# A change to a kernel

A Trainium2 kernel in raw Bass. Each change is traced through the code before it is run; then its result is given, and at the end why.

## The inputs

From the reference program:

~~~python
kernel_name = 'mk_conv_attn_hybrid_d2_conv_nchw384_987a26'
~~~

The reference program's inputs, by name, type and shape:

~~~text
x: float32 [4, 384, 32, 32]
L0_conv_w_qkv: float32 [384, 1152]
L0_conv_w_proj: float32 [384, 384]
L0_conv_b_proj: float32 [384]
L0_conv_table_q: float32 [8, 225, 48]
L0_conv_table_k: float32 [8, 225, 48]
L0_conv_table_v: float32 [8, 225, 48]
L1_attn_mem: float32 [64, 384]
L1_attn_qkv_w: float32 [384, 1152]
L1_attn_qkv_b: float32 [1152]
L1_attn_proj_w: float32 [384, 384]
L1_attn_proj_b: float32 [384]
L1_ffn_gate_w: float32 [384, 4]
L1_ffn_gate_b: float32 [4]
L1_ffn_w1: float32 [4, 384, 1536]
L1_ffn_b1: float32 [4, 1536]
L1_ffn_w2: float32 [4, 1536, 384]
L1_ffn_b2: float32 [4, 384]
~~~

## The kernel

This version passes the check below. Parts that the changes do not touch are left out, as marked.

~~~python
from contextlib import ExitStack
# ... lines 2 to 7 stand in the diff
P = 128
B, C, HH, WW = 4, 384, 32, 32
N = HH * WW
T = B * N
CT = C // P
HEADS = 8
HD = C // HEADS
SPAN = 15
MAXD = 7
# ... lines 17 to 26 left out
EXPERTS = 4
HID = 4 * C
HT = HID // P
MASKED = -1.0e30
class Scope:
# ... lines 32 to 37 left out
    def sb(self, name, shape, dt=F32):
        return self.ctx.enter_context(self.nc.sbuf_tensor(name, shape, dt))
    def ps(self, name, shape, dt=F32):
        return self.ctx.enter_context(self.nc.psum_tensor(name, shape, dt))
    def sem(self, name):
        s = self.ctx.enter_context(self.nc.semaphore(name))
        self.sems.append(s)
        return s
    def clear(self):
        for s in self.sems:
            self.nc.gpsimd.sem_clear(s)
        self.nc.all_engine_barrier()
def norm_qkv(nc, x, w_qkv, tv, mhalf, qs, ks, vs, tve):
    with Scope(nc) as s:
# ... lines 52 to 59 left out
        rstd = s.sb("rstd", [P, B])
# ... lines 61 to 64 left out
        x_in = [s.sem(f"x_in{b}") for b in range(B)]
        w_in = s.sem("w_in")
        grp_step = s.sem("grp_step")
        stat_step = s.sem("stat_step")
        sums = s.sem("sums")
# ... lines 70 to 76 left out
        powed = s.sem("powed0")
        NB = T // 512
# ... lines 79 to 107 left out
            def _(pool):
                pool.memset(grp[:], 1.0 / GROUP).then_inc(grp_step, 1)
                g3 = grp[:].rearrange("p (g r) -> p g r", r=4)
                pool.wait_ge(grp_step, 1)
                pool.affine_select(out=g3, in_=g3, compare_op=ALU.is_ge, fill=0.0, base=0,
                                   pattern=[[-4, 32], [0, 4]], channel_multiplier=1).then_inc(grp_step, 1)
                pool.wait_ge(grp_step, 2)
                pool.affine_select(out=g3, in_=g3, compare_op=ALU.is_ge, fill=0.0, base=3,
                                   pattern=[[4, 32], [0, 4]], channel_multiplier=-1).then_inc(grp_step, 1)
                pool.wait_ge(stat_step, 3 * CT * B + 5)
                pool.tensor_tensor(rstd[:], rstd[:], mhalf[:, 0:B], ALU.pow).then_inc(powed, 1)
# ... lines 119 to 212 left out
def bias_tables(nc, tkq, qs, ks, us, ws):
    with Scope(nc) as s:
# ... lines 215 to 231 left out
            def _(dve):
                dve.memset(qk[:].rearrange("p a b y x -> p (a b y x)"), 0.0)
                dve.memset(win[:].rearrange("p a x e -> p (a x e)"), 0.0)
# ... lines 235 to 249 left out
        with nc.Fori(0, HEADS) as h:
            with nc.Block() as block:
# ... lines 252 to 273 left out
                def _(dve):
                    dve.wait_ge(tab_in, 16)
                    for a, fac in ((0, 1.0), (1, SCALE)):
                        dve.tensor_scalar(ext[0:HD, a, :, lo:lo + SPAN], tab[:, a], fac, None, ALU.mult).then_inc(extended, 1)
                        dve.tensor_scalar(ext[0:HD, a, :, 0:lo], tab[:, a, :, 0:1].broadcast_to([HD, SPAN, lo]),
                                          fac, None, ALU.mult).then_inc(extended, 1)
                        dve.tensor_scalar(ext[0:HD, a, :, lo + SPAN:EXT],
                                          tab[:, a, :, SPAN - 1:SPAN].broadcast_to([HD, SPAN, EXT - lo - SPAN]),
                                          fac, None, ALU.mult).then_inc(extended, 1)
                    evac(dve, 1)
                @block.gpsimd
                def _(pool):
                    pool.wait_ge(extended, 6)
                    for u, (which, c) in enumerate(UNITS):
                        if u >= 2:
                            pool.wait_ge(prod, (u - 1) * 8)
                        rows = CH_ROWS[c]
                        src = ext[:, which, c * 4:c * 4 + rows, 0:WW]
                        src = bass.AP(tensor=src.tensor, offset=src.offset,
                                      ap=[list(src.ap[0]), [1, WW], [EXT, rows], [1, WW]])
                        dst = win[0:HD, u % 2, :, 0:rows * WW].rearrange("d x (r e) -> d x r e", r=rows)
                        pool.tensor_copy(dst, src).then_inc(windows, 1)
                @block.scalar
                def _(act):
                    evac(act, 0)
                @block.tensor
                def _(pe):
# ... lines 301 to 316 left out
def attention(nc, ident, qs, ks, vs, us, ws, tve, os_):
# ... lines 318 to 321 left out
    with Scope(nc) as s:
# ... lines 323 to 325 left out
        wt = s.sb("wt", [P, SPAN * HH, WW])
# ... lines 327 to 334 left out
        strip_lo = s.sb("strip_lo", [P, HH - 4, WW])
        strip_hi = s.sb("strip_hi", [P, HH - 5, WW])
# ... lines 337 to 339 left out
        ps = s.ps("ps_s", [P, 2, 2, 512])
        ptp = s.ps("ptp", [P, 2, 4, P])
        rtp = s.ps("rtp", [P, 4, P])
# ... lines 343 to 349 stand in the diff
        bias_step = s.sem("bias_step")
        exped = s.sem("exped")
        norm_step = s.sem("norm_step")
        normed = s.sem("normed2")
        turned = s.sem("turned")
# ... lines 355 to 359 left out
        o_out = s.sem("o_out")
        with nc.Block() as block:
            @block.vector
            def _(dve):
                dve.memset(kk[:].rearrange("p b n -> p (b n)"), 0.0)
                dve.memset(qg[:].rearrange("p a b n -> p (a b n)"), 0.0)
                dve.memset(pr[:].rearrange("p a y x -> p (a y x)"), 0.0)
                for i in range(HH - 4):
                    k = max(0, i - (HH - 8))
                    dve.tensor_copy(strip_lo[:, i, :], ident[:, k * 32:(k + 1) * 32])
                for i in range(HH - 5):
                    k = min(i, 2)
                    dve.tensor_copy(strip_hi[:, i, :], ident[:, k * 32:(k + 1) * 32])
# ... lines 373 to 381 left out
        NSP = [len(spans(y)) for y in range(HH)]
        with nc.Fori(0, HEADS) as h:
            with nc.Block() as block:
                @block.sync
                def _(sp):
                    def group(g):
                        if g >= 2:
                            sp.wait_ge(scored, GR * (g - 1))
                        sp.dma_start(qg[0:HD, g % 2], qs[bass.ds(h, 1)].rearrange("h d (b n) -> (h d) b n", b=B)[
                            :, :, g * GR * WW:(g + 1) * GR * WW]).then_inc(grp_in[g % 2], 16)
                        sp.dma_start(ug[:, g % 2, 0:3], us[bass.ds(h, 1), g, :, 0:3, :].rearrange("h p c f -> (h p) c f")
                                     ).then_inc(grp_in[g % 2], 16)
                        sp.dma_start(ug[0:96, g % 2, 3], us[bass.ds(h, 1), g, 0:96, 3, :].rearrange("h p f -> (h p) f")
                                     ).then_inc(grp_in[g % 2], 16)
# ... lines 396 to 403 stand in the diff
                        for r in range(CH_ROWS[c]):
                            src = tve[bass.ds(h, 1), c * 4 + r].rearrange("h e d -> (h e) d")
                            sp.dma_start(tvx[r * 32:(r + 1) * 32, c], skewed(src)).then_inc(tv_in, 16)
                    def store(half):
                        sp.wait_ge(o_step, (half + 1) * 8)
                        sp.dma_start(os_[bass.ds(h * HD, HD)].rearrange("c (b n) -> c b n", b=B)[
                            :, :, half * HALF * WW:(half + 1) * HALF * WW],
                            oh[:].rearrange("d b y x -> d b (y x)")).then_inc(o_out, 16)
# ... lines 412 to 416 left out
                    sp.wait_ge(o_out, 32)
                @block.tensor
                def _(pe):
                    def scores(y):
# ... lines 421 to 448 left out
                    def turn(y):
                        pe.wait_ge(normed, y + 1)
                        for i in range(2):
# ... lines 452 to 457 left out
                            mm.then_inc(turned, 1)
# ... lines 459 to 468 left out
                    def values(g, n):
                        pe.wait_ge(pt_copied, 2 * GR * (g + 1))
                        if g == 0:
                            pe.wait_ge(v_in, 16)
# ... lines 473 to 478 left out
                    def table_values(half, n):
                        pe.wait_ge(rt_copied, HALF * (half + 1))
                        if half == 0:
                            pe.wait_ge(tv_in, 16 * SPAN)
                        for q in range(4):
# ... lines 484 to 488 left out
                                    mov = rt[0:rows, c].rearrange("p y (b x) -> p y b x", b=B)[:, :, :, x]
                                    mm = pe.matmul(po[0:HD, i * 64:(i + 1) * 64], tvx[0:rows, c, WW - 1 - x, :], mov,
                                                   start=(c == 0), stop=(c == NCH - 1))
# ... lines 492 to 501 stand in the diff
                        if t == HALF:
                            table_values(0, n)
# ... lines 504 to 509 left out
                def _(dve):
                    def bias(y):
# ... lines 512 to 517 stand in the diff
                            else:
                                r0 = r * HH + a
                                tabl = wt[:, r0:r0 + (b - a - 1) * (HH + 1) + 1:HH + 1, :]
                            if i:
                                dve.wait_ge(bias_step, sum(k - 1 for k in NSP[:y]) + i)
                            ins = dve.tensor_tensor_reduce(
                                pr[:, y % 2, PADR + a:PADR + b, :],
                                ps[:, y % 2].rearrange("p a f -> p (a f)")[:, a * 32:b * 32].rearrange("p (y x) -> p y x", x=WW),
                                tabl, -1.0, nmax[:, y % 2, i - 1:i] if i else BIG, ALU.add, ALU.min,
                                nmax[:, y % 2, i:i + 1])
                            ins.then_inc(biased if i == NSP[y] - 1 else bias_step, 1)
                    def normalise(y):
                        dve.wait_ge(exped, y + 1)
                        dve.reciprocal(rinv[:, y % 2:y % 2 + 1], rsum[:, y % 2:y % 2 + 1]).then_inc(norm_step, 1)
                        dve.wait_ge(norm_step, 2 * y + 1)
                        dve.tensor_scalar(pr[:, y % 2, PADR:PADR + HH, :], pr[:, y % 2, PADR:PADR + HH, :],
                                          rinv[:, y % 2:y % 2 + 1], None, ALU.mult).then_inc(norm_step, 1)
# ... lines 535 to 542 left out
                    def out_values(g, n):
                        dve.wait_ge(vprod, n + 1)
                        if g == NG // 2:
                            dve.wait_ge(o_out, 16)
# ... lines 547 to 549 left out
                    def out_table(n):
                        for q in range(4):
                            dve.wait_ge(vprod, n + q + 1)
                            dve.wait_ge(o_step, n + q)
# ... lines 554 to 573 stand in the diff
                def _(act):
                    for y in range(HH + 1):
                        if y < HH:
# ... lines 577 to 579 left out
                            act.activation(pr[:, y % 2, PADR:PADR + HH, :], pr[:, y % 2, PADR:PADR + HH, :], ACT.Exp,
                                           bias=nmax[:, y % 2, NSP[y] - 1:NSP[y]], scale=-1.0,
# ... lines 582 to 585 left out
                        for i in range(2):
                            act.wait_ge(turned, 2 * t + i + 1)
                            act.activation(pt[:, i * 4:(i + 1) * 4, t % GR, :], ptp[:, i], ACT.Copy).then_inc(pt_copied, 1)
                        act.wait_ge(turned_rel, t + 1)
                        act.activation(rt[:, 0:3, t % HALF, :], rtp[:, 0:3], ACT.Copy)
                        act.activation(rt[0:96, 3, t % HALF, :], rtp[0:96, 3], ACT.Copy).then_inc(rt_copied, 1)
# ... lines 592 to 594 left out
    return bass.AP(tensor=src.tensor, offset=src.offset, ap=[[row, WW], [row, WW], [1, HD]])
def layer_norm(dve, step, n, powed, m, x, bst, bmv, rstd, xn):
    dve.bn_stats(bst, x).then_inc(step, 1)
    dve.wait_ge(step, n + 1)
    dve.bn_aggr(bmv, bst).then_inc(step, 1)
    dve.wait_ge(step, n + 2)
    dve.tensor_scalar(rstd, bmv[:, 1:2], 1e-5, None, ALU.add).then_inc(step, 1)
    dve.wait_ge(powed, m + 1)
    dve.tensor_scalar(xn, x, bmv[:, 0:1], rstd, ALU.subtract, ALU.mult).then_inc(step, 1)
def window(nc, xt, w_proj0, b_proj0, mem_t, mem, qkv_w, qkv_b, qkb, proj_w, proj_b, ident, mhalf, os_, x2):
    NT = N // P
    KEYS = MEM + WIN + P
    with Scope(nc) as s:
# ... lines 608 to 617 left out
        xn = s.sb("xn", [P, 2, C])
        xnt = s.sb("xnt", [P, CT, N])
        bst = s.sb("bst", [P, 6])
        rstd = s.sb("rstdw", [P, 1])
        powed = s.sem("powedw")
        bmv = s.sb("bmv", [P, 2])
# ... lines 624 to 638 left out
        ptr = s.ps("ptr", [P, 2, 4, P])
        wl = s.sem("wl")
# ... lines 641 to 662 left out
        with nc.Block() as block:
            @block.vector
            def _(dve):
                dve.memset(wqk[:].rearrange("p t a h e -> p (t a h e)"), 0.0).then_inc(zer, 1)
                dve.memset(kb[:].rearrange("p t h k -> p (t h k)"), 0.0).then_inc(zer, 1)
                dve.memset(vp[:].rearrange("p t c -> p (t c)"), 0.0).then_inc(zer, 1)
                dve.memset(qt[:].rearrange("p h n -> p (h n)"), 0.0)
                dve.wait_ge(wl, 16 * 20)
                dve.tensor_scalar(bqk[:, 0], bqk[:, 0], SCALE, None, ALU.mult)
            @block.gpsimd
            def _(pool):
                pool.memset(mask[:].rearrange("p a k -> p (a k)"), 0.0).then_inc(msk, 1)
                pool.wait_ge(msk, 1)
                pool.affine_select(out=mask[:, 0, MEM:MEM + WIN], in_=mask[:, 0, MEM:MEM + WIN], compare_op=ALU.is_ge,
                                   fill=MASKED, base=0, pattern=[[1, WIN]], channel_multiplier=-1)
                pool.memset(mask[:, 1, MEM:MEM + WIN], MASKED)
                for a in range(2):
                    m = mask[:, a, MEM + WIN:KEYS]
                    pool.affine_select(out=m, in_=m, compare_op=ALU.is_ge, fill=MASKED, base=0,
                                       pattern=[[-1, P]], channel_multiplier=1).then_inc(msk, 1)
                    pool.wait_ge(msk, 2 + 2 * a)
                    pool.affine_select(out=m, in_=m, compare_op=ALU.is_ge, fill=MASKED, base=WIN,
# ... lines 685 to 691 stand in the diff
                load(wv[:], qkv_w[:, 2 * C:3 * C].rearrange("(t p) n -> p t n", p=P))
                load(wp1[:], proj_w.rearrange("(t p) n -> p t n", p=P))
                load(brow[:, 0], b_proj0.rearrange("(o n) -> o n", o=1).broadcast_to([P, C]))
                load(brow[:, 1], qkv_b[2 * C:3 * C].rearrange("(o n) -> o n", o=1).broadcast_to([P, C]))
                load(brow[:, 2], proj_b.rearrange("(o n) -> o n", o=1).broadcast_to([P, C]))
# ... lines 697 to 707 left out
                sp.wait_ge(wl, 16 * 20)
        with nc.Block() as block:
            @block.scalar
            def _(act):
                for t in range(4):
                    act.activation(kb[0:HD, 2 * t + 1, :, 0:MEM], kb[0:HD, 2 * t, :, 0:MEM], ACT.Copy)
                for t, u in ((1, 0), (3, 2), (5, 4)):
                    act.activation(vp[0:MEM, t], vp[0:MEM, u], ACT.Copy)
            @block.vector
            def _(dve):
                for t, u in ((6, 4), (7, 4)):
                    dve.tensor_copy(vp[0:MEM, t], vp[0:MEM, u])
        def turn_xn(pe, t):
# ... lines 721 to 723 left out
            for c in range(CT):
                mm = pe.matmul(ptr[:, t % 2, c, :], xn[:, t % 2, c * P:(c + 1) * P], ident[:], start=True, stop=True,
                               is_transpose=True)
# ... lines 727 to 764 left out
        with nc.Fori(0, B) as b:
            with nc.Block() as block:
# ... lines 767 to 781 left out
                def _(pool):
                    for t in range(NT):
                        pool.wait_ge(f_step, 6 * t + 5)
                        pool.tensor_tensor(rstd[:], rstd[:], mhalf[:, 0:1], ALU.pow).then_inc(powed, 1)
# ... lines 786 to 836 left out
                def _(dve):
# ... lines 838 to 872 left out
                    def finish(t):
# ... lines 874 to 879 left out
                        dve.tensor_tensor(yn[:].rearrange("p (h d) -> p h d", d=HD), pm[:, 0, 0:C].rearrange("p (h d) -> p h d", d=HD),
                                          rinv[:, t % 2].rearrange("p (h o) -> p h o", o=1).broadcast_to([P, HEADS, HD]),
                                          ALU.mult).then_inc(y_step, 1)
# ... lines 883 to 885 left out
                        dve.tensor_tensor(xo[:, t % 2], pm[:, 1, 0:C], x1[:, t], ALU.add).then_inc(x2_step, 1)
                        dve.wait_ge(x2_step, 2 * t + 2)
                        dve.tensor_tensor(xo[:, t % 2], xo[:, t % 2], brow[:, 2], ALU.add).then_inc(x2_added, 1)
                    for u in range(2 * NT + 1):
                        if u < 2 * NT:
                            t, q = divmod(u, 2)
                            for k in range(4):
# ... lines 893 to 895 left out
                                dve.tensor_tensor_reduce(pr[:, u % 2, k, :], psc[:, k // 2, k % 2, :], mask[:, 1 if t == 0 else 0],
                                                         -1.0, BIG, ALU.add, ALU.min, nmax[:, u % 2, k:k + 1]).then_inc(masked, 1)
# ... lines 898 to 900 left out
                def _(act):
                    for t in range(NT):
                        act.wait_ge(xn_turned, t + 1)
                        act.activation(xnt[:, :, t * P:(t + 1) * P], ptr[:, t % 2, 0:CT, :], ACT.Copy).then_inc(xnt_copied, 1)
                    j = 0
                    for a in range(2):
                        for hp in range(HEADS // 2):
                            for half in range(2):
                                act.wait_ge(qk_done, j + 1)
                                src = pqk[0:HD, j % 2, :]
                                h = 2 * hp
                                if a == 0:
                                    act.activation(qt[0:HD, h, half * 512:(half + 1) * 512], src, ACT.Identity, scale=SCALE,
                                                   bias=bqk[:, 0, h:h + 1]).then_inc(qk_act, 1)
                                else:
# ... lines 916 to 919 left out
                                    act.activation(kb[0:HD, half * 4:half * 4 + 4, h, MEM + WIN:KEYS], s4, ACT.Identity,
                                                   bias=bqk[:, 1, h:h + 1]).then_inc(qk_act, 1)
                                j += 1
                    def copies(u):
                        t, q = divmod(u, 2)
                        for i in range(2):
                            act.wait_ge(p_turned, 2 * u + u // 2 + i + 1)
                            act.activation(pt[:, i], ptr[:, i], ACT.Copy).then_inc(p_copied, 1)
                        if q == 1:
                            act.wait_ge(p_turned, 2 * u + u // 2 + 3)
                            act.activation(yt[:], ptr[:, 0, 0:CT], ACT.Copy).then_inc(y_copied, 1)
                    for u in range(2 * NT + 1):
                        if u < 2 * NT:
                            t, q = divmod(u, 2)
                            for k in range(4):
# ... lines 935 to 937 left out
                                act.activation(pr[:, u % 2, k, :], pr[:, u % 2, k, :], ACT.Exp, bias=nmax[:, u % 2, k:k + 1],
                                               scale=-1.0, accum_out=rsum[:, t % 2, q * 4 + k:q * 4 + k + 1]).then_inc(exped, 1)
# ... lines 940 to 1138 stand in the diff
    qs, ks = dram("qs", (HEADS, HD, T)), dram("ks", (HEADS, HD, T))
    vs = dram("vs", (P, T // P, C))
    tve = dram("tve", (HEADS, SPAN, EXT, HD))
    us = dram("us", (HEADS, 8, P, NCH, 512))
# ... lines 1143 to 1148 stand in the diff
        ident_step = s.sem("ident_step")
        with nc.Block() as block:
            @block.gpsimd
            def _(pool):
                pool.memset(mhalf[:], -0.5)
                pool.memset(ident[:], 1.0).then_inc(ident_step, 1)
                pool.wait_ge(ident_step, 1)
                pool.affine_select(out=ident[:], in_=ident[:], compare_op=ALU.is_equal, fill=0.0, base=0,
                                   pattern=[[-1, P]], channel_multiplier=1)
        norm_qkv(nc, a["x"], a["w_qkv"], a["tv"], mhalf, qs, ks, vs, tve)
        bias_tables(nc, a["tkq"], qs, ks, us, ws)
# ... lines 1160 to 1166 stand in the diff
    from concourse.bass_utils import run_bass_kernel_spmd
    i = {k: np.asarray(v) for k, v in inputs.items()}
    x = i["x"].reshape(B, C, N)
# ... lines 1170 to 1196 left out
~~~

## The check

Each version is built for the chip and then run in the instruction-level simulator with its race detector on. The run must end, and the outputs must be finite and agree with the reference within bounds. A version can fail by a data race, a semaphore race, a deadlock, NaN or inf, wrong values, a read of memory that it has not written, or a refusal by the build. The simulator fills memory that was never written with NaN and refuses most reads of bytes that still belong to an earlier tile.

## Change 1, to the kernel above

~~~diff
--- before.py
+++ after.py
@@ -2,6 +2,7 @@
 import concourse.bass as bass
 from concourse import mybir
 F32 = mybir.dt.float32
+F32R = mybir.dt.float32r
 ACT = mybir.ActivationFunctionType
 ALU = mybir.AluOpType
 AX_X = mybir.AxisListType.X
@@ -343,7 +344,9 @@
         po = s.ps("po", [P, 512])
         strips = s.sem("strips")
         pads = s.sem("pads")
-        k_in, v_in, tv_in, w_in = s.sem("k_in"), s.sem("v_in"), s.sem("tv_in"), s.sem("w_in2")
+        k_in, v_in, tv_in = s.sem("k_in"), s.sem("v_in"), s.sem("tv_in")
+        W_PARTS = [(7, 11), (11, 15), (6, 7), (5, 6), (3, 5), (0, 3)]
+        w_in = [s.sem(f"w_in_{a0}") for a0, a1 in W_PARTS]
         grp_in = [s.sem(f"grp_in{i}") for i in range(2)]
         scored = s.sem("scored")
         biased = s.sem("biased")
@@ -396,8 +399,10 @@
                     sp.dma_start(kk[0:HD].rearrange("d b n -> d (b n)"),
                                  ks[bass.ds(h, 1)].rearrange("h d n -> (h d) n")).then_inc(k_in, 16)
                     group(0)
-                    sp.dma_start(wt[:].rearrange("p r x -> p (r x)"),
-                                 ws[bass.ds(h, 1)].rearrange("h b x a f -> (h b x) (a f)")).then_inc(w_in, 16)
+                    for i, (a0, a1) in enumerate(W_PARTS):
+                        sp.dma_start(wt[:, a0 * HH:a1 * HH, :].rearrange("p r x -> p (r x)"),
+                                     ws[bass.ds(h, 1), :, :, a0:a1, :].rearrange("h b x a f -> (h b x) (a f)")
+                                     ).then_inc(w_in[i], 16)
                     group(1)
                     sp.dma_start(vh[:], vs[:, :, bass.ds(h * HD, HD)]).then_inc(v_in, 16)
                     for c in range(NCH):
@@ -492,10 +497,10 @@
                             mm.then_inc(vprod, 1)
                     pe.wait_ge(k_in, 16)
                     n = 0
-                    for y in range(HH + 1):
+                    for y in range(HH + 2):
                         if y < HH:
                             scores(y)
-                        t = y - 1
+                        t = y - 2
                         if t > 0 and t % GR == 0:
                             values(t // GR - 1, n)
                             n += 1
@@ -512,6 +517,9 @@
                         dve.wait_ge(scored, y + 1)
                         if y >= 2:
                             dve.wait_ge(turned_rel, y - 1)
+                        for i, (a0, a1) in enumerate(W_PARTS):
+                            if y == max(0, MAXD - a1 + 1):
+                                dve.wait_ge(w_in[i], 16)
                         for i, (a, b, r, row) in enumerate(spans(y)):
                             if r is None:
                                 tabl = wt[:, row * HH + a:row * HH + b, :]
@@ -554,20 +562,19 @@
                             o = oh[:, :, :, q * 8:(q + 1) * 8].rearrange("d b y x -> d x y b")
                             dve.tensor_tensor(o, po[0:HD].rearrange("d (x y b) -> d x y b", x=8, b=B), o,
                                               ALU.add).then_inc(o_step, 1)
-                    dve.wait_ge(w_in, 16)
                     n = 0
-                    for y in range(HH + 1):
-                        if y < HH:
-                            bias(y)
-                        t = y - 1
+                    for y in range(HH + 2):
+                        t = y - 2
                         if t > 0 and t % GR == 0:
                             out_values(t // GR - 1, n)
                             n += 1
                         if t == HALF:
                             out_table(n)
                             n += 4
-                        if t >= 0:
-                            normalise(t)
+                        if y < HH:
+                            bias(y)
+                        if 1 <= y <= HH:
+                            normalise(y - 1)
                     out_values(NG - 1, n)
                     out_table(n + 1)
                 @block.scalar
@@ -685,7 +692,6 @@
                                        pattern=[[1, P]], channel_multiplier=-1).then_inc(msk, 1)
             @block.sync
             def _(sp):
-                n = 0
                 def load(dst, src):
                     sp.dma_start(dst, src).then_inc(wl, 16)
                 load(wp0[:], w_proj0.rearrange("(t p) n -> p t n", p=P))
@@ -940,199 +946,313 @@
                         if u >= 1:
                             copies(u - 1)
             s.clear()
-def experts(nc, x2, gate_w, gate_b, w1, b1, w2, b2, ident, mhalf, out):
+def experts(nc, x2, gate_w, gate_b, w1, b1, w2, b2, ident, mhalf, xns, out):
     TB = 512
     TT = TB // P
+    NB = T // TB
+    NTT = T // P
+    HI, LO = 0, 1
+    PASSES = ((HI, HI), (HI, LO), (LO, HI))
+    RING = 3
+    LN_STEPS = 3 * TT + 1
     with Scope(nc) as s:
-        w1s = s.sb("w1s", [P, EXPERTS, CT, HID])
-        w2s = s.sb("w2s", [P, EXPERTS, HT, C])
+        acc = s.sb("acc", [P, NTT, C])
+        xb = s.sb("xb", [P, 2, 2, CT, TB], F32R)
+        wr = s.sb("wr", [P, 2, HT, 2 * CT, P], F32R)
+        stage = s.sb("stage", [P, RING, 2 * CT, P])
+        hs = s.sb("hs", [P, RING, TB])
+        hr = s.sb("hr", [P, 2, RING, TB], F32R)
+        xn = s.sb("xne", [P, 2, C])
+        xs = s.sb("xs", [P, 2, CT, TB])
         gw = s.sb("gw", [P, CT, EXPERTS])
         gb = s.sb("gb", [P, EXPERTS])
-        b1s = s.sb("b1s", [P, EXPERTS, HT])
-        b2s = s.sb("b2s", [EXPERTS, C])
+        b1e = s.sb("b1e", [P, HT])
+        b2e = s.sb("b2e", [P, C])
         tri = s.sb("tri", [P, EXPERTS, EXPERTS])
-        xr = s.sb("xr", [P, TT, C])
-        xn = s.sb("xne", [P, C])
-        xnt = s.sb("xnte", [P, CT, TB])
-        bst = s.sb("bste", [P, 6])
-        rstd = s.sb("rstde", [P, 1])
-        powed = s.sem("powede")
-        bmv = s.sb("bmve", [P, 2])
-        g = s.sb("g", [P, TT, EXPERTS])
-        red = s.sb("red", [P, TT])
-        lt = s.sb("lt", [P, TT, EXPERTS, EXPERTS])
-        eq = s.sb("eq", [P, TT, EXPERTS, EXPERTS])
-        gt = s.sb("gt", [EXPERTS, TT, P])
-        ht = s.sb("ht", [P, HT, TB])
-        pu = s.ps("pu", [P, 3, 512])
-        pd = s.ps("pd", [P, 3, 512])
-        ptr = s.ps("ptre", [P, 4, P])
+        bst = s.sb("bste", [P, TT, 6])
+        bmv = s.sb("bmve", [P, TT, 2])
+        rstd = s.sb("rstde", [P, TT])
+        g = s.sb("g", [P, NTT, EXPERTS])
+        ge = s.sb("ge", [P, NTT])
+        red = s.sb("red", [P, NTT])
+        lt = s.sb("lt", [P, NTT, EXPERTS, EXPERTS])
+        eq = s.sb("eq", [P, NTT, EXPERTS, EXPERTS])
+        pu = s.ps("pu", [P, RING, 512])
+        pd = s.ps("pd", [P, TT, 512])
         pgt = s.ps("pgt", [P, 512])
         wl = s.sem("wle")
         tri_step = s.sem("tri_step")
-        x_in = s.sem("x_in_e")
+        x_in = [s.sem(f"x_in_e{i}") for i in range(NB)]
         ln = s.sem("ln")
+        powed = s.sem("powede")
         turned = s.sem("turned_e")
         copied = s.sem("copied_e")
         g_done = s.sem("g_done")
         g_step = s.sem("g_step")
         g_exp = s.sem("g_exp")
-        gr_step = s.sem("gr_step")
-        gt_done = s.sem("gt_done")
-        gt_copied = s.sem("gt_copied")
+        xn_out = [s.sem(f"xn_out{i}") for i in range(2)]
+        w_in = [s.sem(f"w_in_e{i}") for i in range(RING)]
+        w_hi = s.sem("w_hi")
+        w_lo = s.sem("w_lo")
+        xs_in = [s.sem(f"xs_in{i}") for i in range(2)]
+        x_hi = s.sem("x_hi")
+        x_lo = s.sem("x_lo")
+        b_in = s.sem("b_in")
         up = s.sem("up")
         gelu = s.sem("gelu")
+        h_hi = s.sem("h_hi")
+        h_lo = s.sem("h_lo")
         down = s.sem("down")
+        ge_done = s.sem("ge_done")
         summed = s.sem("summed")
         o_out = s.sem("o_out_e")
         with nc.Block() as block:
             @block.sync
             def _(sp):
+                for i in range(NB):
+                    sp.dma_start(acc[:, i * TT:(i + 1) * TT], x2[i * TB:(i + 1) * TB, :].rearrange("(t p) c -> p t c", p=P)
+                                 ).then_inc(x_in[i], 16)
                 sp.dma_start(gw[:], gate_w.rearrange("(t p) n -> p t n", p=P)).then_inc(wl, 16)
                 sp.dma_start(gb[:], gate_b.rearrange("(o n) -> o n", o=1).broadcast_to([P, EXPERTS])).then_inc(wl, 16)
-                sp.dma_start(b1s[:], b1).then_inc(wl, 16)
-                sp.dma_start(b2s[:], b2).then_inc(wl, 16)
-                for e in range(EXPERTS):
-                    sp.dma_start(w1s[:, e], w1[e].rearrange("(t p) n -> p t n", p=P)).then_inc(wl, 16)
-                    sp.dma_start(w2s[:, e], w2[e].rearrange("(t p) n -> p t n", p=P)).then_inc(wl, 16)
-                sp.wait_ge(wl, 16 * (4 + 2 * EXPERTS))
+                for i in range(NB):
+                    sp.wait_ge(copied, TT * (i + 1))
+                    sp.dma_start(xns[i], xs[:, i % 2].rearrange("p t n -> p (t n)")).then_inc(xn_out[i % 2], 16)
+                for i in range(2):
+                    sp.wait_ge(xn_out[i], 16 * NB // 2)
             @block.gpsimd
             def _(pool):
                 pool.memset(tri[:].rearrange("p j e -> p (j e)"), 1.0).then_inc(tri_step, 1)
                 pool.wait_ge(tri_step, 1)
                 pool.affine_select(out=tri[:], in_=tri[:], compare_op=ALU.is_gt, fill=0.0, base=0,
-                                   pattern=[[-1, EXPERTS], [1, EXPERTS]], channel_multiplier=0)
-        with nc.Fori(0, T // TB) as blk:
+                                   pattern=[[-1, EXPERTS], [1, EXPERTS]], channel_multiplier=0).then_inc(tri_step, 1)
+                for i in range(NB):
+                    pool.wait_ge(ln, LN_STEPS * i + 2 * TT + 1)
+                    pool.tensor_tensor(rstd[:], rstd[:], mhalf[:, 0:TT], ALU.pow).then_inc(powed, 1)
+            @block.tensor
+            def _(pe):
+                def gates(t):
+                    pe.wait_ge(copied, t + 1)
+                    for c in range(CT):
+                        mm = pe.matmul(pgt[:, t * EXPERTS:(t + 1) * EXPERTS],
+                                       xs[:, t // TT % 2, c, t % TT * P:(t % TT + 1) * P], gw[:, c],
+                                       start=(c == 0), stop=(c == CT - 1), skip_group_check=True)
+                    mm.then_inc(g_done, 1)
+                pe.wait_ge(wl, 32)
+                for t in range(NTT):
+                    i, k = divmod(t, TT)
+                    pe.wait_ge(ln, LN_STEPS * i + 2 * TT + 1 + k + 1)
+                    if t >= 2:
+                        pe.wait_ge(copied, t - 1)
+                    for c in range(CT):
+                        mm = pe.matmul(pd[:, t % 2, c * P:(c + 1) * P], xn[:, t % 2, c * P:(c + 1) * P], ident[:],
+                                       start=True, stop=True, is_transpose=True)
+                    mm.then_inc(turned, 1)
+                    if t >= 1:
+                        gates(t - 1)
+                gates(NTT - 1)
+            @block.scalar
+            def _(act):
+                for t in range(NTT):
+                    i, k = divmod(t, TT)
+                    src = pd[:, t % 2, 0:C].rearrange("p (c n) -> p c n", c=CT)
+                    act.wait_ge(turned, t + 1)
+                    if i >= 2 and k == 0:
+                        act.wait_ge(xn_out[i % 2], 16 * (i // 2))
+                        act.wait_ge(g_done, TT * (i - 1))
+                    act.activation(xs[:, i % 2, :, k * P:(k + 1) * P], src, ACT.Copy).then_inc(copied, 1)
+                act.wait_ge(g_step, 3)
+                act.activation(g[:], g[:], ACT.Exp).then_inc(g_exp, 1)
+            @block.vector
+            def _(dve):
+                for i in range(NB):
+                    n = LN_STEPS * i
+                    dve.wait_ge(x_in[i], 16)
+                    for k in range(TT):
+                        dve.bn_stats(bst[:, k], acc[:, i * TT + k]).then_inc(ln, 1)
+                    for k in range(TT):
+                        dve.wait_ge(ln, n + k + 1)
+                        if k == 0 and i >= 1:
+                            dve.wait_ge(ln, n)
+                        dve.bn_aggr(bmv[:, k], bst[:, k]).then_inc(ln, 1)
+                    dve.wait_ge(ln, n + 2 * TT)
+                    dve.tensor_scalar(rstd[:], bmv[:, :, 1], 1e-5, None, ALU.add).then_inc(ln, 1)
+                    dve.wait_ge(powed, i + 1)
+                    for k in range(TT):
+                        t = i * TT + k
+                        if t >= 2:
+                            dve.wait_ge(turned, t - 1)
+                        dve.tensor_scalar(xn[:, t % 2], acc[:, t], bmv[:, k, 0:1], rstd[:, k:k + 1],
+                                          ALU.subtract, ALU.mult).then_inc(ln, 1)
+                n = [0]
+                def step(ins):
+                    ins.then_inc(g_step, 1)
+                    n[0] += 1
+                    dve.wait_ge(g_step, n[0])
+                def over(a, e):
+                    return a.rearrange("p (t o) -> p t o", o=1).broadcast_to([P, NTT, e])
+                FULL = [P, NTT, EXPERTS, EXPERTS]
+                dve.wait_ge(g_done, NTT)
+                scores = pgt[:, 0:NTT * EXPERTS].rearrange("p (t e) -> p t e", e=EXPERTS)
+                step(dve.tensor_tensor(g[:], scores, gb[:].rearrange("p (o e) -> p o e", o=1).broadcast_to([P, NTT, EXPERTS]),
+                                       ALU.add))
+                step(dve.tensor_reduce(red[:], g[:], AX_X, ALU.max))
+                step(dve.tensor_tensor(g[:], g[:], over(red[:], EXPERTS), ALU.subtract))
+                dve.wait_ge(g_exp, 1)
+                step(dve.tensor_reduce(red[:], g[:], AX_X, ALU.add))
+                step(dve.reciprocal(red[:], red[:]))
+                step(dve.tensor_tensor(g[:], g[:], over(red[:], EXPERTS), ALU.mult))
+                for_e = g[:].rearrange("p t (o e) -> p t o e", o=1).broadcast_to(FULL)
+                for_j = g[:].rearrange("p t (j o) -> p t j o", o=1).broadcast_to(FULL)
+                dve.wait_ge(tri_step, 2)
+                dve.tensor_tensor(lt[:], for_e, for_j, ALU.is_lt)
+                step(dve.tensor_tensor(eq[:], for_e, for_j, ALU.is_equal))
+                step(dve.tensor_tensor(eq[:], eq[:], tri[:].rearrange("p (o j) e -> p o j e", o=1).broadcast_to(FULL), ALU.mult))
+                step(dve.tensor_tensor(lt[:], lt[:], eq[:], ALU.add))
+                step(dve.tensor_reduce(eq[:, :, 0, :], lt[:].rearrange("p t j e -> p t e j"), AX_X, ALU.add))
+                step(dve.scalar_tensor_tensor(out=g[:], in0=eq[:, :, 0, :], scalar=1.5, in1=g[:], op0=ALU.is_lt, op1=ALU.mult))
+                step(dve.tensor_reduce(red[:], g[:], AX_X, ALU.add))
+                step(dve.tensor_scalar(red[:], red[:], 1e-9, None, ALU.add))
+                step(dve.reciprocal(red[:], red[:]))
+                step(dve.tensor_tensor(g[:], g[:], over(red[:], EXPERTS), ALU.mult))
+        NJ = NB * HT
+        LAG = 2
+        def expert(e, last):
             with nc.Block() as block:
                 @block.sync
                 def _(sp):
-                    sp.dma_start(xr[:], x2[bass.ds(blk * TB, TB), :].rearrange("(t p) c -> p t c", p=P)).then_inc(x_in, 16)
-                    sp.wait_ge(summed, TT * (1 + EXPERTS))
-                    sp.dma_start(out[bass.ds(blk * TB, TB), :].rearrange("(t p) c -> p t c", p=P), xr[:]).then_inc(o_out, 16)
-                    sp.wait_ge(o_out, 16)
+                    one = bass.ds(e, 1)
+                    def weights(m):
+                        if m >= RING:
+                            sp.wait_ge(w_lo, m - RING + 1)
+                        sp.dma_start(stage[:, m % RING, 0:CT], w1[one].rearrange("e (t p) n -> p (e t) n", p=P)[
+                            :, :, m * P:(m + 1) * P]).then_inc(w_in[m % RING], 16)
+                        sp.dma_start(stage[:, m % RING, CT:2 * CT].rearrange("p t n -> p (t n)"),
+                                     w2[one].rearrange("e k n -> (e k) n")[m * P:(m + 1) * P, :]).then_inc(w_in[m % RING], 16)
+                    def tokens(i):
+                        if i >= 2:
+                            sp.wait_ge(x_hi, i - 1)
+                            sp.wait_ge(x_lo, i - 1)
+                        sp.dma_start(xs[:, i % 2].rearrange("p t n -> p (t n)"), xns[i]).then_inc(xs_in[i % 2], 16)
+                    tokens(0)
+                    weights(0)
+                    weights(1)
+                    tokens(1)
+                    sp.dma_start(b1e[:], b1[:, one, :].rearrange("p e m -> p (e m)")).then_inc(b_in, 16)
+                    sp.dma_start(b2e[:], b2[one, :].broadcast_to([P, C])).then_inc(b_in, 16)
+                    for m in range(2, HT):
+                        weights(m)
+                    for i in range(2, NB):
+                        tokens(i)
+                    if last:
+                        for i in range(NB):
+                            sp.wait_ge(summed, 2 * TT * (i + 1))
+                            sp.dma_start(out[i * TB:(i + 1) * TB, :].rearrange("(t p) c -> p t c", p=P),
+                                         acc[:, i * TT:(i + 1) * TT]).then_inc(o_out, 16)
+                        sp.wait_ge(o_out, 16 * NB)
                 @block.gpsimd
                 def _(pool):
-                    for t in range(TT):
-                        pool.wait_ge(ln, 4 * t + 3)
-                        pool.tensor_tensor(rstd[:], rstd[:], mhalf[:, 0:1], ALU.pow).then_inc(powed, 1)
+                    def split_x(i):
+                        pool.wait_ge(x_hi, i + 1)
+                        pool.tensor_tensor(xb[:, i % 2, LO], xs[:, i % 2], xb[:, i % 2, HI].bitcast(F32),
+                                           ALU.subtract).then_inc(x_lo, 1)
+                    split_x(0)
+                    for m in range(HT):
+                        pool.wait_ge(w_hi, m + 1)
+                        pool.tensor_tensor(wr[:, LO, m], stage[:, m % RING], wr[:, HI, m].bitcast(F32),
+                                           ALU.subtract).then_inc(w_lo, 1)
+                    for i in range(1, NB):
+                        split_x(i)
                 @block.tensor
                 def _(pe):
-                    for t in range(TT):
-                        pe.wait_ge(ln, 4 * (t + 1))
-                        if t >= 1:
-                            pe.wait_ge(copied, t)
-                        for c in range(CT):
-                            mm = pe.matmul(ptr[:, c, :], xn[:, c * P:(c + 1) * P], ident[:], start=True, stop=True,
-                                           is_transpose=True)
-                        mm.then_inc(turned, 1)
-                    pe.wait_ge(copied, TT)
-                    for t in range(TT):
-                        for c in range(CT):
-                            mm = pe.matmul(pgt[:, t * EXPERTS:(t + 1) * EXPERTS], xnt[:, c, t * P:(t + 1) * P], gw[:, c],
-                                           start=(c == 0), stop=(c == CT - 1), skip_group_check=True)
-                    mm.then_inc(g_done, 1)
-                    j = d = 0
-                    for e in range(EXPERTS):
-                        for m in range(HT):
-                            if j >= 3:
-                                pe.wait_ge(gelu, j - 2)
+                    def first(j):
+                        i, m = divmod(j, HT)
+                        if m == 0:
+                            pe.wait_ge(x_lo, i + 1)
+                        if i == 0:
+                            pe.wait_ge(w_lo, m + 1)
+                        if j >= RING:
+                            pe.wait_ge(gelu, j - RING + 1)
+                        n = 0
+                        for a, b in PASSES:
                             for c in range(CT):
-                                mm = pe.matmul(pu[:, j % 3, :], w1s[:, e, c, m * P:(m + 1) * P], xnt[:, c, :],
-                                               start=(c == 0), stop=(c == CT - 1))
-                            mm.then_inc(up, 1)
-                            j += 1
-                        if e == 0:
-                            pe.wait_ge(g_step, 13)
-                            for t in range(TT):
-                                mm = pe.matmul(ptr[0:EXPERTS, t, :], g[:, t, :], ident[:], start=True, stop=True,
-                                               is_transpose=True)
-                            mm.then_inc(gt_done, 1)
-                            pe.wait_ge(gt_copied, 1)
-                            for t in range(TT):
-                                if d >= 3:
-                                    pe.wait_ge(summed, d - 2)
-                                pe.matmul(pd[:, d % 3, 0:C], gt[:, t, :], b2s[:], start=True, stop=True).then_inc(down, 1)
-                                d += 1
+                                mm = pe.matmul(pu[:, j % RING, :], wr[:, a, m, c, :], xb[:, i % 2, b, c, :],
+                                               start=(n == 0), stop=(n == 3 * CT - 1))
+                                n += 1
+                        mm.then_inc(up, 1)
+                    def second(j):
+                        i, m = divmod(j, HT)
+                        pe.wait_ge(h_lo, j + 1)
                         for t in range(TT):
-                            pe.wait_ge(summed, d - 2)
-                            for m in range(HT):
-                                if t == 0:
-                                    pe.wait_ge(gelu, e * HT + m + 1)
-                                mm = pe.matmul(pd[:, d % 3, 0:C], ht[:, m, t * P:(t + 1) * P], w2s[:, e, m],
-                                               start=(m == 0), stop=(m == HT - 1))
-                            mm.then_inc(down, 1)
-                            d += 1
+                            if m == 0 and i >= 1:
+                                pe.wait_ge(summed, 2 * TT * (i - 1) + TT + t + 1)
+                            for n, (a, b) in enumerate(PASSES):
+                                mm = pe.matmul(pd[:, t, 0:C], hr[:, a, j % RING, t * P:(t + 1) * P],
+                                               wr[:, b, m, CT:2 * CT, :],
+                                               start=(m == 0 and n == 0), stop=(m == HT - 1 and n == 2))
+                        mm.then_inc(down, 1)
+                    for j in range(NJ + LAG):
+                        if j < NJ:
+                            first(j)
+                        if j >= LAG:
+                            second(j - LAG)
                 @block.scalar
                 def _(act):
-                    for t in range(TT):
-                        act.wait_ge(turned, t + 1)
-                        act.activation(xnt[:, :, t * P:(t + 1) * P], ptr[:, 0:CT, :], ACT.Copy).then_inc(copied, 1)
-                    act.wait_ge(g_step, 3)
-                    act.activation(g[:], g[:], ACT.Exp).then_inc(g_exp, 1)
-                    j = 0
-                    for e in range(EXPERTS):
-                        for m in range(HT):
-                            act.wait_ge(up, j + 1)
-                            if e >= 1:
-                                act.wait_ge(down, TT * (e + 1))
-                            act.activation(ht[:, m, :], pu[:, j % 3, :], ACT.Gelu, bias=b1s[:, e, m:m + 1]).then_inc(gelu, 1)
-                            j += 1
-                        if e == 0:
-                            act.wait_ge(gt_done, 1)
-                            act.activation(gt[:], ptr[0:EXPERTS], ACT.Copy).then_inc(gt_copied, 1)
+                    act.wait_ge(b_in, 32)
+                    for j in range(NJ):
+                        act.wait_ge(up, j + 1)
+                        if j >= RING:
+                            act.wait_ge(h_lo, j - RING + 1)
+                        act.activation(hs[:, j % RING], pu[:, j % RING, :], ACT.Gelu, bias=b1e[:, j % HT:j % HT + 1]
+                                       ).then_inc(gelu, 1)
                 @block.vector
                 def _(dve):
-                    dve.wait_ge(x_in, 16)
-                    for t in range(TT):
-                        if t >= 1:
-                            dve.wait_ge(turned, t)
-                        dve.wait_ge(ln, 4 * t)
-                        layer_norm(dve, ln, 4 * t, powed, t, xr[:, t], bst[:], bmv[:], rstd[:], xn[:])
-                    n = [0]
-                    def step(ins):
-                        ins.then_inc(g_step, 1)
-                        n[0] += 1
-                        dve.wait_ge(g_step, n[0])
-                    def over(a, e):
-                        return a.rearrange("p (t o) -> p t o", o=1).broadcast_to([P, TT, e])
-                    dve.wait_ge(g_done, 1)
-                    scores = pgt[:, 0:TT * EXPERTS].rearrange("p (t e) -> p t e", e=EXPERTS)
-                    step(dve.tensor_tensor(g[:], scores, gb[:].rearrange("p (o e) -> p o e", o=1).broadcast_to([P, TT, EXPERTS]),
-                                           ALU.add))
-                    step(dve.tensor_reduce(red[:], g[:], AX_X, ALU.max))
-                    step(dve.tensor_tensor(g[:], g[:], over(red[:], EXPERTS), ALU.subtract))
-                    dve.wait_ge(g_exp, 1)
-                    step(dve.tensor_reduce(red[:], g[:], AX_X, ALU.add))
-                    step(dve.reciprocal(red[:], red[:]))
-                    step(dve.tensor_tensor(g[:], g[:], over(red[:], EXPERTS), ALU.mult))
-                    for_e = g[:].rearrange("p t (o e) -> p t o e", o=1).broadcast_to([P, TT, EXPERTS, EXPERTS])
-                    for_j = g[:].rearrange("p t (j o) -> p t j o", o=1).broadcast_to([P, TT, EXPERTS, EXPERTS])
-                    dve.tensor_tensor(lt[:], for_e, for_j, ALU.is_lt)
-                    step(dve.tensor_tensor(eq[:], for_e, for_j, ALU.is_equal))
-                    step(dve.tensor_tensor(eq[:], eq[:], tri[:].rearrange("p (o j) e -> p o j e", o=1).broadcast_to(
-                        [P, TT, EXPERTS, EXPERTS]), ALU.mult))
-                    step(dve.tensor_tensor(lt[:], lt[:], eq[:], ALU.add))
-                    step(dve.tensor_reduce(eq[:, :, 0, :], lt[:].rearrange("p t j e -> p t e j"), AX_X, ALU.add))
-                    step(dve.scalar_tensor_tensor(out=g[:], in0=eq[:, :, 0, :], scalar=1.5, in1=g[:], op0=ALU.is_lt, op1=ALU.mult))
-                    step(dve.tensor_reduce(red[:], g[:], AX_X, ALU.add))
-                    dve.tensor_scalar(red[:], red[:], 1e-9, None, ALU.add).then_inc(gr_step, 1)
-                    dve.wait_ge(gr_step, 1)
-                    dve.reciprocal(red[:], red[:]).then_inc(gr_step, 1)
-                    dve.wait_ge(gr_step, 2)
-                    step(dve.tensor_tensor(g[:], g[:], over(red[:], EXPERTS), ALU.mult))
-                    d = 0
-                    for t in range(TT):
-                        dve.wait_ge(down, d + 1)
-                        dve.tensor_tensor(xr[:, t], pd[:, d % 3, 0:C], xr[:, t], ALU.add).then_inc(summed, 1)
-                        d += 1
-                    for e in range(EXPERTS):
+                    def split_w(m):
+                        dve.wait_ge(w_in[m % RING], 32 * (m // RING + 1))
+                        dve.tensor_copy(wr[:, HI, m], stage[:, m % RING]).then_inc(w_hi, 1)
+                    def split_x(i):
+                        dve.wait_ge(xs_in[i % 2], 16 * (i // 2 + 1))
+                        if i >= 2:
+                            dve.wait_ge(up, HT * (i - 1))
+                        dve.tensor_copy(xb[:, i % 2, HI], xs[:, i % 2]).then_inc(x_hi, 1)
+                    def biases(i):
+                        for t in range(i * TT, (i + 1) * TT):
+                            dve.scalar_tensor_tensor(out=acc[:, t], in0=b2e[:], scalar=ge[:, t:t + 1], in1=acc[:, t],
+                                                     op0=ALU.mult, op1=ALU.add).then_inc(summed, 1)
+                    def sums(i):
+                        dve.wait_ge(down, HT * (i + 1))
                         for t in range(TT):
-                            dve.wait_ge(down, d + 1)
-                            dve.wait_ge(summed, d - TT + 1)
-                            dve.scalar_tensor_tensor(out=xr[:, t], in0=pd[:, d % 3, 0:C], scalar=g[:, t, e:e + 1], in1=xr[:, t],
-                                                     op0=ALU.mult, op1=ALU.add).then_inc(summed, 1)
-                            d += 1
+                            dve.wait_ge(summed, 2 * TT * i + t + 1)
+                            dve.scalar_tensor_tensor(out=acc[:, i * TT + t], in0=pd[:, t, 0:C],
+                                                     scalar=ge[:, i * TT + t:i * TT + t + 1],
+                                                     in1=acc[:, i * TT + t], op0=ALU.mult, op1=ALU.add).then_inc(summed, 1)
+                    split_x(0)
+                    for m in range(RING):
+                        split_w(m)
+                    dve.tensor_copy(ge[:], g[:, :, bass.ds(e, 1)].rearrange("p t e -> p (t e)")).then_inc(ge_done, 1)
+                    dve.wait_ge(b_in, 32)
+                    dve.wait_ge(ge_done, 1)
+                    for j in range(NJ + LAG):
+                        if j < NJ:
+                            dve.wait_ge(gelu, j + 1)
+                            if j >= RING:
+                                dve.wait_ge(down, j - RING + 1)
+                            dve.tensor_copy(hr[:, HI, j % RING], hs[:, j % RING]).then_inc(h_hi, 1)
+                            dve.wait_ge(h_hi, j + 1)
+                            dve.tensor_tensor(hr[:, LO, j % RING], hs[:, j % RING], hr[:, HI, j % RING].bitcast(F32),
+                                              ALU.subtract).then_inc(h_lo, 1)
+                            if j + RING < HT:
+                                split_w(j + RING)
+                            if j % HT == 2 and j // HT + 1 < NB:
+                                split_x(j // HT + 1)
+                            if j % HT == HT // 2:
+                                biases(j // HT)
+                        if j >= LAG and (j - LAG) % HT == HT - 1:
+                            sums((j - LAG) // HT)
             s.clear()
+        s.clear()
+        with nc.Fori(0, EXPERTS - 1) as e:
+            expert(e, False)
+        expert(EXPERTS - 1, True)
 def build(nc, a):
     def dram(name, shape):
         return nc.dram_tensor(name, shape, F32, kind="Internal").ap()
@@ -1143,6 +1263,7 @@
     ws = dram("ws", (HEADS, B, WW, SPAN, N))
     os_ = dram("os_", (C, T))
     x2 = dram("x2", (T, C))
+    xns = dram("xns", (T // 512, P, CT * 512))
     with Scope(nc) as s:
         ident = s.sb("ident", [P, P])
         mhalf = s.sb("mhalf", [P, B])
@@ -1160,7 +1281,7 @@
         attention(nc, ident, qs, ks, vs, us, ws, tve, os_)
         window(nc, a["xt"], a["w_proj"], a["b_proj"], a["mem_t"], a["mem"], a["qkv_w"], a["qkv_b"], a["qkb"],
                a["proj_w"], a["proj_b"], ident, mhalf, os_, x2)
-        experts(nc, x2, a["gate_w"], a["gate_b"], a["w1"], a["b1"], a["w2"], a["b2"], ident, mhalf, a["out"])
+        experts(nc, x2, a["gate_w"], a["gate_b"], a["w1"], a["b1"], a["w2"], a["b2"], ident, mhalf, xns, a["out"])
 def kernel(**inputs):
     import numpy as np
     import concourse.bacc as bacc
~~~

### Trace

1. Hunks in order.
 - `F32R` alias added.
 - Attention semaphores: the single `w_in` becomes six, one per `W_PARTS` range.
 - Attention SP: one load of `wt` becomes six row-range loads.
 - Attention PE: loop to `HH + 2`, `t = y - 2`.
 - Attention DVE: per-part waits in `bias`; `out_values`/`out_table` now lag two rows; `normalise(y - 1)` stays after `bias(y)`.
 - Window: unused-looking `n = 0` dropped on SP.
 - `experts` rewritten: a setup block over all tokens, new DRAM `xns`, then `expert(e, last)` with hi/lo F32R splits; PSUM `pu`, `pd`, `pgt`; about forty semaphores.
 - `build` adds `xns`.

2. `W_PARTS`: does each row wait before its rows of `wt` are read? The wait fires at `y == max(0, 7 - a1 + 1)`: parts (7,11) and (11,15) at 0, (6,7) at 1, (5,6) at 2, (3,5) at 3, (0,3) at 5. The diagonal stride `HH + 1` raises the table row by one per key row, so the row is key − y + 7. Query 0 needs rows ≥ 7, query 3 rows ≥ 4, query 5 rows ≥ 2. Every need is met. `spans` itself is left out. The ranges cover 0..14 exactly, and each destination is (a1−a0)·1024 elements on both sides. Each part has its own semaphore reaching 16.

3. Attention lag: is there a cycle? DVE at y runs `bias(y)`, which waits `turned_rel >= y - 1`, so turn(y−2). PE does that turn in trip y after scores(y). The turn waits `normed` for y−2, produced by DVE in trip y−1. Exp(y−2) is done by ACT before. ACT trip y copies t = y−1, turned in PE trip y+1 after scores(y+1); nothing there needs ACT's copy of y−1. It runs free.

 `out_values` now stands before `bias(y)`. At t = GR, values(0) wants `pt_copied` for tiles through y−3, turned in PE trip y−1 and copied in ACT trip y−2. None of these depends on `bias(y)`. At the end y = 33 turns tile 31; normalise(31) ran at y = 32. The loops meet. The buffer waits inside `scores` and `turn` are left out; the printed pr, rsum and nmax reuse goes through turned_rel of y−2, which implies exp and normalise of that row.

4. Space. Bytes per partition: acc 49152, xb 24576, wr 73728, stage 9216, hs 6144, hr 12288, xn 3072, xs 12288, b2e 1536, lt and eq 4096, and small tiles plus `ident` near 1600. Total about 197,700 of about 212,800. PSUM: 3 + 4 + 1 = 8 banks, all of it.

5. Setup, layer norm. Per block DVE increments `ln` 4 + 4 + 1 + 4 = 13 = `LN_STEPS`. Block 0: aggr k waits k+1, rstd waits 8, Pool waits 9, normalise raises 10..13. PE waits `13i + 9 + k + 1`: 10 for tile 0. Block 1 starts aggr after 13, so bmv is no longer read. `mhalf[:, 0:TT]` has four columns, B = 4. `xn[t % 2]` is rewritten after `turned >= t - 1`, tile t−2. The ring holds.

6. Setup, PSUM and xs. `pd[:, t % 2]` is overwritten after `copied >= t - 1`. Gates put 32 groups of four columns in the one bank of `pgt`. The Trainium skill's PSUM page says a start clears bits of the whole bank but not data; groups run one after another, so finished columns survive. DVE reads only at `g_done` 32. ACT rewrites xs at block 2 after `xn_out[0] >= 16` and `g_done >= 4`; block 3 after `xn_out[1] >= 16` and 8. SP ends at 64 for each. PE waits `wl` 32 before gates, so gb reaches DVE through g_done.

7. Gate chain: 3 steps, Exp on ACT, then reduce and reciprocal and onward, each followed by its own wait. `lt` has no increment, but `eq` follows it on the same queue and its count is waited; the queue is in order. `tri_step` 2 covers the affine_select. All semaphores clear at the outer `s.clear()`.

8. Weights ring in `expert`. m = 3: SP waits `w_lo >= 1`, Pool's subtract of slot 0, itself after `w_hi >= 1`. Each slot gets two loads, 32; DVE waits 32 then 64. DVE issues split_w(3) in trip j = 0 after gelu(0); PE first(0) needs only w_lo 1 and x_lo 1, supplied beforehand by split_x(0) and split_w(0). m = 11 falls in j = 8. No wait points forward.

9. Tokens. tokens(2) waits x_hi and x_lo ≥ 1. split_x(2) at j = 14 waits xs_in[0] 32 and `up >= 12`, block 0's last first(). Pool's LO write follows x_hi 3, hence up as well. Pool reaches split_x(1) after LO of m = 11, fed by DVE j = 8; PE wants it at j = 12. Fine.

10. Inner pipeline. first(j) waits gelu j−2, freeing pu[j % 3]; ACT waits h_lo j−2, freeing hs; DVE waits down j−2, second(j−3), freeing hr. PE issues second(j−3) in trip j−1. So DVE's trip j is fed. Last: j = 97 runs second(95), then sums(7).

11. `summed`: does the count match? biases(0) at j = 6 gives 4; sums(0) at j = 13 gives 8; biases(1) at j = 18 gives 12. PE second(12) waits 5 + t, the read of each pd bank. sums(1) waits 9 + t, the bias on that acc tile. For `last`, out waits 8(i+1), 64 at the end, and `o_out` 128. Each `pd[:, t]` is a full bank of its own, so interleaved groups do not clear one another.

12. Legality and values. The three products HI·HI, HI·LO, LO·HI restore nearly fp32; every F32R operand is written as F32R by DVE or Pool, from SBUF only. Shapes: first is [128 c, 128 hid] with 512 columns; second moves 384 columns. ge·b2e plus ge·pd equals the former gates·b2 plus the scaled sum. `"p t e -> p (t e)"` with a size-one e joins like `"h p c f -> (h p) c f"` on a sliced h; a register offset on a DVE read is new, and the Trainium skill does not say how the builder treats it.

13. Clears: tokens(7), all weights and b_in are waited by DVE before the block ends, so no load is pending at `s.clear()`.

Nothing printed fails. The riskiest new access is PE's overwrite of `pd[:, t]` at m = 0, closed by `pe.wait_ge(summed, 2 * TT * (i - 1) + TT + t + 1)`. The remaining doubt is the build's view of F32R and the dynamic slice. The forecast is a pass.

Verdict before the run: it passes the check (chance of passing: 83 in 100).

### Result

The version passed the check.

## Why change 1 passed

A near version was refused by the build:

~~~text
ValueError: only gpsimd can initiate dmas that cast (dtypes that differ, or float32r to float32r), but attempted to cast in_=AP(tensor=SBTensorHandle(name='xb', shape=VecI64([128, 2, 2, 3, 512]), dtype=dt.float32r, base_partition=0, manual_sbuf_range=None, manual_base_name=None, donated_from=None), offset=0, ap=[[6144, 128], [1, 3072]], const_val=None, runtime_checks=(), dep_tracking_offset=None) to out=AP(tensor=DRamTensorHandle(name='xns', shape=VecI64([8, 128, 3072]), dtype=dt.float32r, base_partition=0, manual_sbuf_range=None, manual_base_name=None, donated_from=None), offset=0, ap=[[3072, 128], [1, 3072]], const_val=None, runtime_checks=(), dep_tracking_offset=None)
[cut]
~~~

From that version to this one (the hunks that bear on the fault; 9 others are left out):

~~~diff
--- before.py
+++ after.py
@@ -1015,6 +1016,6 @@
                 sp.dma_start(gb[:], gate_b.rearrange("(o n) -> o n", o=1).broadcast_to([P, EXPERTS])).then_inc(wl, 16)
                 for i in range(NB):
-                    sp.wait_ge(lo_done, TT * (i + 1))
-                    sp.dma_start(xns[i], xb[:, i % 2].rearrange("p s t n -> p (s t n)")).then_inc(xn_out[i % 2], 16)
+                    sp.wait_ge(copied, TT * (i + 1))
+                    sp.dma_start(xns[i], xs[:, i % 2].rearrange("p t n -> p (t n)")).then_inc(xn_out[i % 2], 16)
                 for i in range(2):
                     sp.wait_ge(xn_out[i], 16 * NB // 2)
@@ -1131,8 +1122,4 @@
                 def _(sp):
                     one = bass.ds(e, 1)
-                    def tokens(i):
-                        if i >= 2:
-                            sp.wait_ge(up, HT * (i - 1))
-                        sp.dma_start(xb[:, i % 2].rearrange("p s t n -> p (s t n)"), xns[i]).then_inc(xb_in[i % 2], 16)
                     def weights(m):
                         if m >= RING:
@@ -1142,29 +1129,38 @@
                         sp.dma_start(stage[:, m % RING, CT:2 * CT].rearrange("p t n -> p (t n)"),
                                      w2[one].rearrange("e k n -> (e k) n")[m * P:(m + 1) * P, :]).then_inc(w_in[m % RING], 16)
+                    def tokens(i):
+                        if i >= 2:
+                            sp.wait_ge(x_hi, i - 1)
+                            sp.wait_ge(x_lo, i - 1)
+                        sp.dma_start(xs[:, i % 2].rearrange("p t n -> p (t n)"), xns[i]).then_inc(xs_in[i % 2], 16)
+                    tokens(0)
                     weights(0)
-                    tokens(0)
                     weights(1)
+                    tokens(1)
                     sp.dma_start(b1e[:], b1[:, one, :].rearrange("p e m -> p (e m)")).then_inc(b_in, 16)
                     sp.dma_start(b2e[:], b2[one, :].broadcast_to([P, C])).then_inc(b_in, 16)
                     for m in range(2, HT):
                         weights(m)
-                    for i in range(1, NB):
+                    for i in range(2, NB):
                         tokens(i)
-                        if last and i >= 2:
-                            store(i - 2)
                     if last:
-                        store(NB - 2)
-                        store(NB - 1)
+                        for i in range(NB):
+                            sp.wait_ge(summed, 2 * TT * (i + 1))
+                            sp.dma_start(out[i * TB:(i + 1) * TB, :].rearrange("(t p) c -> p t c", p=P),
+                                         acc[:, i * TT:(i + 1) * TT]).then_inc(o_out, 16)
                         sp.wait_ge(o_out, 16 * NB)
-                def store(i):
-                    nc.sync.wait_ge(summed, 2 * TT * (i + 1))
-                    nc.sync.dma_start(out[i * TB:(i + 1) * TB, :].rearrange("(t p) c -> p t c", p=P),
-                                      acc[:, i * TT:(i + 1) * TT]).then_inc(o_out, 16)
                 @block.gpsimd
                 def _(pool):
+                    def split_x(i):
+                        pool.wait_ge(x_hi, i + 1)
+                        pool.tensor_tensor(xb[:, i % 2, LO], xs[:, i % 2], xb[:, i % 2, HI].bitcast(F32),
+                                           ALU.subtract).then_inc(x_lo, 1)
+                    split_x(0)
                     for m in range(HT):
                         pool.wait_ge(w_hi, m + 1)
                         pool.tensor_tensor(wr[:, LO, m], stage[:, m % RING], wr[:, HI, m].bitcast(F32),
                                            ALU.subtract).then_inc(w_lo, 1)
+                    for i in range(1, NB):
+                        split_x(i)
                 @block.tensor
                 def _(pe):
@@ -1214,4 +1210,9 @@
                         dve.wait_ge(w_in[m % RING], 32 * (m // RING + 1))
                         dve.tensor_copy(wr[:, HI, m], stage[:, m % RING]).then_inc(w_hi, 1)
+                    def split_x(i):
+                        dve.wait_ge(xs_in[i % 2], 16 * (i // 2 + 1))
+                        if i >= 2:
+                            dve.wait_ge(up, HT * (i - 1))
+                        dve.tensor_copy(xb[:, i % 2, HI], xs[:, i % 2]).then_inc(x_hi, 1)
                     def biases(i):
                         for t in range(i * TT, (i + 1) * TT):
@@ -1260,5 +1264,5 @@
     os_ = dram("os_", (C, T))
     x2 = dram("x2", (T, C))
-    xns = nc.dram_tensor("xns", (T // 512, P, 2 * CT * 512), F32R, kind="Internal").ap()
+    xns = dram("xns", (T // 512, P, CT * 512))
     with Scope(nc) as s:
         ident = s.sb("ident", [P, P])
~~~

It could most easily have broken in the spill of the normalised tokens. The matmul operand `xb` is F32R, and SP's queue may not carry that dtype. Here SP stores the plain fp32 buffer: `sp.dma_start(xns[i], xs[:, i % 2].rearrange("p t n -> p (t n)"))`, into `xns = dram("xns", (T // 512, P, CT * 512))`, which `dram` makes F32. `tokens` reloads fp32 into `xs`. F32R appears only afterwards: DVE's `split_x` copies `xs` into `xb[:, i % 2, HI]`, and Pool writes `xb[:, i % 2, LO]`.

The near version stored `xb[:, i % 2]` from SP into an F32R `xns`. The build stopped there: "only gpsimd can initiate dmas that cast (dtypes that differ, or float32r to float32r)". The message names exactly that pair, `xb` [128, 2, 2, 3, 512] to `xns` [8, 128, 3072]. The DMA page of the Trainium skill agrees: a float32r source is read as float32, so a float32r destination always casts, and casting belongs to GpSimd. The old `tokens` made the reverse F32R transfer on SP; the same rule likely refuses it (not run). Weights obey the rule too: SP fills F32 `stage`, and DVE and Pool write `wr`.

On a chip. No chip run of this version is shown, and a pass in the simulator leaves that open.

The trace in hindsight. The forecast was right. The nearest was step 12, "every F32R operand is written as F32R by DVE or Pool, from SBUF only"; it holds, but it was used for matmul operands. No step asked which dtype each SP transfer carries, so the risk shown by the near version was left unclosed. Recounts hold: 13 `ln` increments a block, `summed` 4, 8, 12 up to 64, `o_out` 128, eight PSUM banks, about 197,700 bytes. Steps 2 and 3 rest in part on left-out lines of `spans`, `scores` and `turn`. The pass settles, for the build and simulator, the doubts about F32R matmuls and the `bass.ds(e, 1)` read on DVE.

To carry over. When a change brings in float32r tiles, check the dtype on both sides of every DMA issued from SP: float32r to float32r counts as a cast and is refused, so move fp32 and let a compute engine write the float32r copy.
